# Cross-attention, differential attention, then a ternary-weight GELU feed-forward with quantized output

A Trainium2 kernel in raw Bass, and a series of changes to it. Each change is traced through the code, then its result is given.

The kernel is one block of five engine programs that share fixed SBUF buffers and the eight PSUM banks. `tile_a` handles the cross-attention for each of eight token tiles: the tensor engine transposes and multiplies, the scalar and vector engines empty the banks, and the sync engine loads most inputs. A batch norm and a two-pass `hb` loop follow, then eight attention heads; during the heads the vector engine also turns weight tiles into ternary tiles in `ternary`, and the scalar engine counts their non-zero entries in `count`. The last phases are the feed-forward and the quantized output. Order between engines comes from counted semaphores, with most wait values computed from the loop indices; `Own.done` makes the vector engine wait for each instruction passed to it.

## The inputs

The reference program's inputs, by name, type and shape:

~~~text
x: float32 [16, 64, 1024]
ctx_2048: float32 [16, 1601, 1024]
L0_xattn_conv_w: float32 [64, 64]
L0_xattn_conv_b: float32 [64]
L0_xattn_bn_gamma: float32 [64]
L0_xattn_bn_beta: float32 [64]
L0_attn_Wq: float32 [1024, 1024]
L0_attn_Wk: float32 [1024, 1024]
L0_attn_Wv: float32 [1024, 1024]
L0_attn_Wo: float32 [1024, 1024]
L0_attn_lambda_q1: float32 [64]
L0_attn_lambda_k1: float32 [64]
L0_attn_lambda_q2: float32 [64]
L0_attn_lambda_k2: float32 [64]
L0_attn_g: float32 [128]
L0_ffn_W1: float32 [4096, 1024]
L0_ffn_b1: float32 [4096]
L0_ffn_W2: float32 [1024, 4096]
L0_ffn_b2: float32 [1024]
~~~

## The kernel

This version passes the check below. Parts that the changes do not touch are left out, as marked.

~~~python
from contextlib import ExitStack
import math
import numpy as np
import concourse.bass as bass
from concourse import mybir
F32 = mybir.dt.float32
F16 = mybir.dt.float16
ALU = mybir.AluOpType
ACT = mybir.ActivationFunctionType
AX = mybir.AxisListType
RED = bass.bass_isa.ReduceOp
P = 128
B, C, N = 16, 64, 1024
M = 1601
NT = B * C // P
NC = N // P
BANK = 512
G = (M + BANK - 1) // BANK
MT = (M + P - 1) // P
TAIL = M - (MT - 1) * P
STEPS = 4 * (G - 1) + 1
UNITS = 60
USES = UNITS // 4
H = 8
D = 64
HID = 4096
HC = HID // P
WT = HID * N // P // 1024
EPS = 1e-5
LAMBDA_INIT = 0.8 - 0.6 * math.exp(-0.3 * 12)
X_SCALE = 1024.0
H_RANGE = 32000.0
ROUND = 1.5 * 2.0 ** 23
QMAX = 7.0
C_ID, C_PAIR, C_MASK, C_ONE, C_W = 0, P, 2 * P, 2 * P + D, 2 * P + D + P
def constants():
    c = np.zeros((P, C_W), np.float32)
    i = np.arange(P)
    c[:, C_ID:C_ID + P] = np.eye(P)
    c[:, C_PAIR:C_PAIR + P] = 0.5 * (i[:, None] % C == i[None, :] % C)
    c[:, C_MASK:C_MASK + D] = np.where(np.arange(D)[None, :] <= i[:, None] % C, 0.0, -1e30)
    c[:, C_ONE:C_ONE + P] = 1.0
    return c
def build(nc, x, ctx, conv_wT, conv_b, bn_gamma, bn_beta, wqkv, wo, lambdas, g_in, w1t, b1, w2t, b2, consts, out):
    with ExitStack() as stack:
        sem = lambda name: stack.enter_context(nc.semaphore(name))
        BASE = nc.sbuf_base + (-nc.sbuf_base) % 32
        def sb(name, shape, at, dt=F32):
            return nc.alloc_sbuf_tensor_at(name, shape, dt, offset=BASE + at)
        KB = 1024
# ... lines 51 to 84 left out
        def small(name, shape):
            n = 4 * int(np.prod(shape[1:]))
            t = sb(name, shape, at[0])
            at[0] += n + (-n) % 32
            return t
# ... lines 90 to 117 left out
        ps = stack.enter_context(nc.psum_tensor("ps", [P, 8 * BANK], F32))
        bank = lambda k, n=BANK: ps[:, k * BANK:k * BANK + n]
        s_dram = nc.dram_tensor("s_dram", [NT, P, N], F32).ap()
        t1_dram = nc.dram_tensor("t1_dram", [N, HID], F16).ap()
        t2_dram = nc.dram_tensor("t2_dram", [HID, N], F16).ap()
# ... lines 123 to 127 left out
        t1_v = t1_dram.rearrange("(c p) (h f) -> h p c f", p=P, f=P)
        t2_v = t2_dram.rearrange("(h p) n -> h p n", p=P)
        flat = lambda a: a.rearrange("p a n -> p (a n)")
        flat4 = lambda a: a.rearrange("p a b n -> p (a b n)")
        def pick(t, i):
            return t[:, bass.ds(i, 1), :].rearrange("p a n -> p (a n)")
        passed = sem("passed")
        cst_in, x0_in, x_in = sem("cst_in"), sem("x0_in"), sem("x_in")
        ctx_in = [sem(f"ctx_in{g}") for g in range(G)]
        w_in = [sem(f"w_in{i}") for i in range(2)]
        w_used = sem("w_used")
        vec = sem("vec")
        var_ready, root_ready = sem("var_ready"), sem("root_ready")
        x1s_ready, s_ready, s_stored = sem("x1s_ready"), sem("s_ready"), sem("s_stored")
        tr_ready = sem("tr_ready")
        tr_free = [sem(f"tr_free{k}") for k in range(4)]
        e_done = sem("e_done")
        nmax_ready, exp_done, attn_ready = sem("nmax_ready"), sem("exp_done"), sem("attn_ready")
        pv_done = sem("pv_done")
        xr_act, xr_dve = sem("xr_act"), sem("xr_dve")
        cv_done, cv_free = sem("cv_done"), sem("cv_free")
        bn_st, bn_part, bn_avg, bn_ready = sem("bn_st"), sem("bn_part"), sem("bn_avg"), sem("bn_ready")
        wmax_ready, wmax_all, s_in = sem("wmax_ready"), sem("wmax_all"), sem("s_in")
        relu_done, xs_ready = sem("relu_done"), sem("xs_ready")
        x2_tr, x2_act, x2_dve = sem("x2_tr"), sem("x2_act"), sem("x2_dve")
        wqkv_in = [sem(f"wqkv_in{i}") for i in range(3)]
        wo_in = sem("wo_in")
# ... lines 155 to 159 left out
        a_out = [sem("a_act"), sem("a_dve")]
        oT_out = [sem("oT_act"), sem("oT_dve")]
        sh_ready, p_ready, a_ready = sem("sh_ready"), sem("p_ready"), sem("a_ready")
        sq_done, on_ready = sem("sq_done"), sem("on_ready")
        lam_ready, lam_exp, tz = sem("lam_ready"), sem("lam_exp"), sem("tz")
        w2_in = [sem(f"w2_in{i}") for i in range(2)]
        t_ready, t_counted = sem("t_ready"), sem("t_counted")
        t_stored = [sem(f"t_stored{i}") for i in range(2)]
        pr_done, x3_done, x3_tr, x3_hi, x3_lo = sem("pr_done"), sem("x3_done"), sem("x3_tr"), sem("x3_hi"), sem("x3_lo")
        tot_ready, tot_sum, al_ready = sem("tot_ready"), sem("tot_sum"), sem("al_ready")
        bmax_ready, bmax_all = sem("bmax_ready"), sem("bmax_all")
        t_in = [sem(f"t_in{k}") for k in range(4)]
        b2_in = sem("b2_in")
        h_done, g_ready, h_high, h_ready = sem("h_done"), sem("g_ready"), sem("h_high"), sem("h_ready")
        t2_used, y_done, y_out, y_max, y_all = sem("t2_used"), sem("y_done"), sem("y_out"), sem("y_max"), sem("y_all")
        z_ready, q_ready, d_vec, out_stored = sem("z_ready"), sem("q_ready"), sem("d_vec"), sem("out_stored")
        def apart(eng):
            eng.sem_inc(passed, 1)
        class Own:
            def __init__(self, eng, s, start=0):
                self.eng, self.s, self.start, self.n = eng, s, start, 0
            def done(self, ins):
                ins.then_inc(self.s, 1)
                self.n += 1
                self.eng.wait_ge(self.s, self.start + self.n)
        block = stack.enter_context(nc.Block())
        @block.sync
        def _(sp):
            sp.dma_start(tok[:, 0, :], x_v[:, 0, :]).then_inc(x0_in, 16)
            sp.dma_start(cst[:, :], consts).then_inc(cst_in, 16)
            def load_ctx(p, g):
                t0, nt = 4 * g, (4 if g < G - 1 else 1)
                for b in range(2):
                    src = ctx[bass.ds(2 * p + b, 1), t0 * P:min(M, (t0 + nt) * P), :]
                    if nt > 1:
                        sp.dma_start(ctx_sb[:, b, t0:t0 + nt, :], src.rearrange("a (t p) n -> p (a t) n", p=P))\
                          .then_inc(ctx_in[g], 16)
                    else:
                        sp.dma_start(ctx_sb[0:TAIL, b, t0, :], src.rearrange("a p n -> p (a n)"))\
                          .then_inc(ctx_in[g], 16)
            load_ctx(0, 0)
            for b in range(2):
                r = slice(C * b, C * b + C)
                sp.dma_start(conv_bd[r, r], conv_wT).then_inc(cst_in, 16)
                for i, a in enumerate((conv_b, bn_gamma, bn_beta)):
                    sp.dma_start(cols[r, i:i + 1], a.rearrange("(p a) -> p a", a=1)).then_inc(cst_in, 16)
            sp.dma_start(cols[:, 3:4], g_in.rearrange("(p a) -> p a", a=1)).then_inc(cst_in, 16)
            sp.dma_start(b1_sb[:, :], b1).then_inc(cst_in, 16)
            sp.dma_start(lam_sb[:, 0:4 * D], lambdas.partition_broadcast(P)).then_inc(cst_in, 16)
            sp.dma_start(tok[:, 1:NT, :], x_v[:, 1:NT, :]).then_inc(x_in, 16)
            for g in range(1, G):
# ... lines 211 to 217 left out
            sp.dma_start(xo[:, :, :], s_dram.rearrange("t p n -> p t n")).then_inc(s_in, 16)
            sp.wait_ge(e_done, STEPS * NT)
            for i in range(3):
                sp.dma_start(wqkv_sb[:, i], wqkv[0, :, i]).then_inc(wqkv_in[i], 16)
            sp.wait_ge(w_used, 2 * WT)
            def load_w2(h, i):
                sp.dma_start(w_buf[:, i % 2, :], pick(w_v[i // 4], 4 * h + i % 4)).then_inc(w2_in[i % 2], 16)
# ... lines 225 to 229 left out
            def refill(h, last):
                for i in range(8):
# ... lines 232 to 238 left out
                          .then_inc(wqkv_in[1], 16)
                    if i == 7 and not last:
                        sp.wait_ge(v_done, 2 * h + 2)
                        sp.dma_start(wqkv_sb[:, 2], wqkv[bass.ds(h + 1, 1), :, 2].rearrange("a p c f -> p (a c) f"))\
                          .then_inc(wqkv_in[2], 16)
                    sp.wait_ge(t_ready, 8 * h + i + 1)
                    apart(sp)
                    if i < 6:
                        load_w2(h, i + 2)
                    elif not last:
                        load_w2(h + 1, i - 6)
                    sp.dma_start(pick(t_v[i // 4], 4 * h + i % 4), t_out[:, i % 2, :]).then_inc(t_stored[i % 2], 16)
            with sp.Fori(0, H - 1) as h:
                refill(h, False)
            refill(H - 1, True)
            for i in range(2):
                sp.wait_ge(t_stored[i], 16 * WT)
            sp.wait_ge(t_counted, 2 * WT)
            sp.wait_ge(x3_tr, 2 * NT)
            for k in range(4):
# ... lines 259 to 274 left out
            for k in range(4):
                if k < 3:
                    sp.wait_ge(t2_used, HC + k - 3)
                else:
                    sp.wait_ge(y_done, 8)
                sp.dma_start(t_buf[:, k, :], t2_v[k]).then_inc(t_in[k], 16)
# ... lines 281 to 290 left out
        def _(pool):
            for b in range(2):
                pool.memset(conv_bd[C * b:C * b + C, C * (1 - b):C * (1 - b) + C], 0.0).then_inc(tz, 1)
            pool.wait_ge(wmax_ready, 2)
            pool.partition_all_reduce(thr[:, 0, :], thr[:, 1, :], P, RED.max).then_inc(wmax_all, 1)
            pool.wait_ge(bmax_ready, 1)
            pool.partition_all_reduce(al[:, 0:1], al[:, 1:2], P, RED.max).then_inc(bmax_all, 1)
            pool.wait_ge(y_max, 1)
            pool.partition_all_reduce(ym[:, 17:18], ym[:, 16:17], P, RED.max).then_inc(y_all, 1)
        @block.scalar
        def _(act):
            A = act.activation
            def sqrt(n, view=slice(0, NT)):
                act.wait_ge(var_ready, n)
                A(rs[:, 1, view], rs[:, 0, view], ACT.Sqrt).then_inc(root_ready, 1)
            def load_w(p, i):
                act.dma_start(w_buf[:, i % 2, :], pick(w_v[i // 4], 4 * p + i % 4)).then_inc(w_in[i % 2], 16)
# ... lines 308 to 310 left out
            for k in range(2):
                act.wait_ge(tr_ready, k + 1)
                A(flat(x1T[:, 2 * k:2 * k + 2, :]), bank(4 + k, 2 * P), ACT.Copy).then_inc(tr_free[k], 1)
            sqrt(2, slice(1, NT))
            def tile_a(p, last):
                for s in range(STEPS):
                    if s != 1:
                        act.wait_ge(e_done, STEPS * p + max(s - 1, 0))
                    for k in range(2):
                        n = BANK if s < STEPS - 1 else 4 * TAIL
                        act.wait_ge(tr_ready, UNITS * p + (4 + 4 * s + k + 1))
                        A(ctxT[:, s % 2, k, 0:n], bank(4 + k, n), ACT.Copy).then_inc(tr_free[k], 1)
                    if 2 <= s < 10:
                        i = s - 2
                        if not (last and i >= 6):
                            act.wait_ge(w_used, 8 * p + (i + 1))
                            load_w(p + (i + 2) // 8, (i + 2) % 8)
                    if s == 10 and not last:
                        act.wait_ge(s_ready, p + 2)
                        act.dma_start(s_dram[bass.ds(p + 1, 1)].rearrange("a p n -> p (a n)"), s_buf[:, :])\
                           .then_inc(s_stored, 16)
                act.wait_ge(nmax_ready, p + 1)
                A(prob[:, :], ps[:, 0:M], ACT.Exp, bias=nmx[:, 0:1], accum_out=zs[:, 0:1]).then_inc(exp_done, 1)
                act.wait_ge(pv_done, G * p + G)
                A(xr_sb[:, 0:BANK], bank(0), ACT.Copy).then_inc(xr_act, 1)
                if not last:
                    for k in range(2):
                        act.wait_ge(tr_ready, UNITS * p + (4 + 56 + k + 1))
                        A(flat(x1T[:, 2 * k:2 * k + 2, :]), bank(4 + k, 2 * P), ACT.Copy).then_inc(tr_free[k], 1)
# ... lines 340 to 348 left out
            def norm_half(hb):
                for k in range(4):
                    t = 4 * hb + k
                    A(pick(tok, t), pick(tok, t), ACT.Relu, bias=bnm[:, 7:8], scale=bnm[:, 6:7]).then_inc(relu_done, 1)
                act.wait_ge(var_ready, hb + 4)
                A(rs[:, 1, 0:4], rs[:, 0, 0:4], ACT.Sqrt).then_inc(root_ready, 1)
                for k in range(4):
                    act.wait_ge(x2_tr, 8 * hb + (2 * k + 1))
                    apart(act)
                    A(x2T[:, 0:4, bass.ds(P * (4 * hb + k), P)], bank(4 + 2 * (k % 2)).rearrange("p (c n) -> p c n", n=P),
                      ACT.Copy).then_inc(x2_act, 1)
            with act.Fori(0, 2) as hb:
                norm_half(hb)
            def count(h, i):
                act.wait_ge(t_counted, 8 * h + i)
                act.wait_ge(t_ready, 8 * h + i + 1)
                A(o_cnt[:, :], t_out[:, i % 2, :], ACT.Square, accum_out=wacc[:, i // 4, 1, i % 4:i % 4 + 1])\
                    .then_inc(t_counted, 1)
            def finish(h):
                act.wait_ge(at_done, 2 * h - 1)
                A(flat(aT[:, 0:4, :]), bank(6), ACT.Copy).then_inc(a_out[0], 1)
                act.wait_ge(o_done, h)
                A(flat(o_sq[:, :, :]), ps[:, 4 * BANK:6 * BANK], ACT.Square).then_inc(sq_done, 1)
                act.wait_ge(var_ready, h + 5)
                A(rs[:, 1, :], rs[:, 0, :], ACT.Sqrt).then_inc(root_ready, 1)
            def put_oT(h):
                act.wait_ge(ot_done, 2 * h - 1)
                apart(act)
                A(pick(oT, h - 1)[:, 0:BANK], bank(6), ACT.Copy, scale=cols[:, 3:4]).then_inc(oT_out[0], 1)
            def exps(h):
                act.wait_ge(sh_ready, h + 1)
                A(flat4(sm[:, :, :, :]), flat4(sm[:, :, :, :]), ACT.Exp, scale=float(D) ** -0.5).then_inc(p_ready, 1)
            def head(h, first):
                count(h, 0)
# ... lines 383 to 410 left out
            act.wait_ge(al_ready, 1)
            act.sem_inc(g_ready, 8)
            with act.Fori(0, HC // 4) as i:
                for k in range(4):
                    for j in range(2):
                        n = 2 * k + j
                        act.wait_ge(h_done, 8 * i + (n + 1))
                        act.wait_ge(h_ready, 8 * i + (n + 1))
                        apart(act)
                        A(g_buf[:, j, :], bank(n), ACT.Gelu, bias=b1_sb[:, bass.ds(4 * i + k, 1)],
                          scale=al[:, 2:3]).then_inc(g_ready, 1)
            act.wait_ge(d_vec, 2)
            for t in range(NT):
                A(y[:, t, :], y[:, t, :], ACT.Copy, scale=ym[:, 20:21], bias=ROUND).then_inc(z_ready, 1)
        @block.tensor
        def _(pe):
            mm = pe.matmul
            def put_x1T(ready, free):
                pe.wait_ge(x1s_ready, ready)
                for k in range(4):
                    if free is not None:
                        pe.wait_ge(tr_free[k], free)
                    for j in range(2):
                        c = 2 * k + j
                        ins = pe.transpose(bank(4 + k)[:, j * P:j * P + P], x1s[:, c * P:c * P + P], ident)
                    ins.then_inc(tr_ready, 1)
            pe.wait_ge(cst_in, 16 * 12)
            pe.wait_ge(tz, 2)
            put_x1T(1, None)
            def transposes(p, s):
# ... lines 441 to 443 left out
                for k in range(4):
                    pe.wait_ge(tr_free[k], USES * p + (1 + s))
                    b = k % 2
                    for i in range(4):
                        if s < STEPS - 1:
                            c = 2 * j + k // 2
                            ins = pe.transpose(bank(4 + k)[:, i * P:i * P + P],
                                               ctx_sb[:, b, 4 * g + i, c * P:c * P + P], ident)
                        else:
                            c = 4 * (k // 2) + i
                            ins = pe.transpose(bank(4 + k)[:, i * TAIL:i * TAIL + TAIL],
                                               ctx_sb[0:TAIL, b, MT - 1, c * P:c * P + P], ident[0:TAIL, 0:TAIL])
                    ins.then_inc(tr_ready, 1)
            def energies(p, s):
                g, j = divmod(s, 4)
                if s == 8:
                    pe.wait_ge(cv_free, 2 * p)
                for k in range(4):
                    pe.wait_ge(tr_free[k], USES * p + (2 + s))
                if s < STEPS - 1:
                    for i in range(2):
                        c = 2 * j + i
                        for b in range(2):
                            ins = mm(bank(g)[C * b:C * b + C, :], x1T[:, c, C * b:C * b + C],
                                     ctxT[:, s % 2, 2 * i + b, :], start=(c == 0), stop=(c == NC - 1))
                else:
                    for c in range(NC):
                        for b in range(2):
                            ins = mm(bank(g)[C * b:C * b + C, 0:TAIL], x1T[:, c, C * b:C * b + C],
                                     ctxT[:, s % 2, 2 * (c // 4) + b, (c % 4) * TAIL:(c % 4 + 1) * TAIL],
                                     start=(c == 0), stop=(c == NC - 1))
                ins.then_inc(e_done, 1)
            def tile_a(p, last):
                for s in range(STEPS + 1):
                    if s < STEPS:
                        transposes(p, s)
                    if s > 0:
                        energies(p, s - 1)
                pe.wait_ge(attn_ready, p + 1)
                for k in range(4):
                    pe.wait_ge(tr_free[k], USES * p + (1 + STEPS))
                    for i in range(4 if k < 3 else 1):
                        m0 = (4 * k + i) * P
                        n = min(P, M - m0)
                        ins = pe.transpose(bank(4 + k)[0:n, i * P:i * P + P], prob[:, m0:m0 + n], ident)
                    ins.then_inc(tr_ready, 1)
                for mt in range(MT):
                    if mt % 4 == 0:
                        pe.wait_ge(tr_free[mt // 4], USES * p + (2 + STEPS))
                    n = P if mt < MT - 1 else TAIL
                    for hf in range(2):
                        for b in range(2):
                            ins = mm(bank(hf)[C * b:C * b + C, :], attnT[0:n, mt, C * b:C * b + C],
                                     ctx_sb[0:n, b, mt, hf * BANK:hf * BANK + BANK], start=(mt == 0), stop=(mt == MT - 1))
                    if mt % 4 == 3 or mt == MT - 1:
                        ins.then_inc(pv_done, 1)
                if not last:
                    put_x1T(p + 2, USES * p + (2 + STEPS))
                for hf, s in enumerate((xr_act, xr_dve)):
                    pe.wait_ge(s, p + 1)
                    mm(bank(2 + hf), conv_bd[:, :], xr_sb[:, hf * BANK:hf * BANK + BANK], start=True, stop=True)\
                        .then_inc(cv_done, 1)
# ... lines 506 to 510 left out
            with pe.Fori(0, 2) as hb:
                for k in range(4):
                    pe.wait_ge(xs_ready, 4 * hb + (k + 1))
                    for j in range(2):
                        if k >= 2:
                            pe.wait_ge(x2_act if j == 0 else x2_dve, 4 * hb + (k - 1))
                        elif k < 2:
                            pe.wait_ge(x2_act if j == 0 else x2_dve, 4 * hb + 0)
                        for i in range(4):
                            c = 4 * j + i
                            ins = pe.transpose(bank(4 + 2 * (k % 2) + j)[:, i * P:i * P + P],
                                               xs[:, k % 2, c * P:c * P + P], ident)
                        ins.then_inc(x2_tr, 1)
            pe.wait_ge(x2_act, NT)
            pe.wait_ge(x2_dve, NT)
            def proj_T(h, w, w_sem, b0, done, frees):
                pe.wait_ge(w_sem, 16 * h + 16)
                for s, n in frees:
                    pe.wait_ge(s, n)
                for hf in range(2):
                    for c in range(NC):
                        ins = mm(bank(b0 + hf), wqkv_sb[:, w, c, :], x2T[:, c, hf * BANK:hf * BANK + BANK],
                                 start=(c == 0), stop=(c == NC - 1))
                    ins.then_inc(done, 1)
            def finish(h):
                pe.wait_ge(a_ready, 2 * h)
                for j in range(2):
                    pe.wait_ge(oT_out[j], h - 1)
                    for i in range(4):
                        ins = pe.transpose(bank(6 + j)[:, i * P:i * P + P], a_bd[:, 4 * j + i, :], ident)
                    ins.then_inc(at_done, 1)
                for j in range(2):
                    pe.wait_ge(a_out[j], h)
                    pe.wait_ge(v_out[j], h)
                    for i in range(4):
                        t = 4 * j + i
                        ins = mm(bank(4 + j)[:, i * P:i * P + P], aT[:, t, :], v_sb[:, t, :], start=True, stop=True)
                ins.then_inc(o_done, 1)
            def put_oT(h):
                pe.wait_ge(on_ready, h)
                for j in range(2):
                    for i in range(4):
                        ins = pe.transpose(bank(6 + j)[:, i * P:i * P + P], o_n[:, 4 * j + i, :], ident)
                    ins.then_inc(ot_done, 1)
            def head(h, first):
                proj_T(h, 0, wqkv_in[0], 0, q_done, [] if first else [(v_out[0], h), (v_out[1], h)])
                proj_T(h, 1, wqkv_in[1], 2, k_done, [] if first else [(k_out[0], h), (k_out[1], h)])
                if not first:
                    finish(h)
# ... lines 560 to 566 left out
                                     start=(c == 0), stop=(c == NC - 1))
                    ins.then_inc(v_done, 1)
                if not first:
                    put_oT(h)
                for j in range(2):
                    pe.wait_ge(k_out[j], h + 1)
                apart(pe)
                for t in range(NT):
                    for b in range(2):
                        for u in range(2):
                            tk = slice(t * P + C * b, t * P + C * b + C)
                            ins = mm(bank(4 + u)[C * b:C * b + C, t * D:t * D + D], qT[D * u:D * u + D, tk],
                                     kT[D * u:D * u + D, tk], start=True, stop=True)
# ... lines 580 to 587 left out
            pe.wait_ge(wo_in, 16)
            pe.wait_ge(oT_out[0], H)
            pe.wait_ge(oT_out[1], H)
            pe.wait_ge(al_ready, 1)
            for t in range(NT + 1):
# ... lines 593 to 650 left out
        def _(dve):
            V = dve
            def inverse_root(own, v, root, inv, tmp):
                own.done(V.reciprocal(inv, root))
                own.done(V.tensor_tensor(tmp, inv, inv, ALU.mult))
                own.done(V.tensor_tensor(tmp, tmp, v, ALU.mult))
                own.done(V.tensor_scalar(tmp, tmp, -0.5, 1.5, ALU.mult, ALU.add))
                own.done(V.tensor_tensor(inv, inv, tmp, ALU.mult))
            own = Own(V, vec)
            def first_stats(t):
                for j in range(2):
                    own.done(V.bn_stats(st[:, j, :], tok[:, t, j * BANK:j * BANK + BANK]))
                own.done(V.bn_aggr(mv[:, t, :], st[:, 0:2, :]))
            def make_x1(o, t, n, first=False):
                apart(V)
                o.done(V.tensor_copy(cur[:, 0:1], mv[:, bass.ds(t, 1), 0:1].rearrange("p a n -> p (a n)")))
                apart(V)
                o.done(V.tensor_copy(cur[:, 1:2], rs[:, 2, bass.ds(t, 1)]))
                V.tensor_scalar(x1s[:, :], pick(tok, t), cur[:, 0:1], cur[:, 1:2], ALU.subtract, ALU.mult)\
                    .then_inc(x1s_ready, 1)
                V.wait_ge(x1s_ready, n)
                if not first:
                    V.wait_ge(s_stored, 16 * (n - 1))
                V.tensor_tensor(s_buf[:, :], pick(tok, t), x1s[:, :], ALU.add).then_inc(s_ready, 1)
                V.wait_ge(s_ready, n)
                apart(V)
                o.done(V.tensor_copy(pick(tok, t), x1s[:, :]))
            V.wait_ge(x0_in, 16)
            first_stats(0)
            V.tensor_scalar(rs[:, 0, 0:1], mv[:, 0, 1:2], EPS, None, ALU.add).then_inc(var_ready, 1)
            V.wait_ge(root_ready, 1)
            inverse_root(own, rs[:, 0, 0:1], rs[:, 1, 0:1], rs[:, 2, 0:1], t8[:, 0:1])
# ... lines 683 to 692 left out
            VEC0 = own.n
            VEC_A = 20
            V.wait_ge(cst_in, 16 * 12)
            def tile_a(p, last):
                o = Own(V, vec, VEC_A * p + VEC0)
                for s in range(STEPS):
                    if s != 1:
                        V.wait_ge(e_done, STEPS * p + max(s - 1, 0))
                    for k in range(2, 4):
                        n = BANK if s < STEPS - 1 else 4 * TAIL
                        V.wait_ge(tr_ready, UNITS * p + (4 + 4 * s + k + 1))
                        V.tensor_copy(ctxT[:, s % 2, k, 0:n], bank(4 + k, n)).then_inc(tr_free[k], 1)
                    if 1 <= s <= 8:
                        i = s - 1
                        V.wait_ge(w_in[i % 2], 64 * p + 16 * (i // 2 + 1))
                        V.tensor_reduce(wmx[:, i // 4, bass.ds(4 * p + i % 4, 1)], w_buf[:, i % 2, :], AX.X, ALU.max,
                                        apply_absolute_value=True).then_inc(w_used, 1)
                    if s == 3 and not last:
                        make_x1(o, p + 1, p + 2)
                    if s in (5, 9, 12):
                        g = (s - 5) // 4 if s < 12 else 2
                        V.wait_ge(e_done, STEPS * p + 4 * (g + 1))
                        o.done(V.tensor_reduce(mx4[:, g:g + 1], bank(g), AX.X, ALU.max))
                V.wait_ge(e_done, STEPS * p + STEPS)
                o.done(V.tensor_reduce(mx4[:, 3:4], bank(3, TAIL), AX.X, ALU.max))
                V.tensor_reduce(nmx[:, :], mx4[:, :], AX.X, ALU.max, negate=True).then_inc(nmax_ready, 1)
                V.wait_ge(exp_done, p + 1)
                o.done(V.reciprocal(cs[:, 0:1], zs[:, :]))
                V.tensor_scalar(prob[:, :], prob[:, :], cs[:, 0:1], None, ALU.mult).then_inc(attn_ready, 1)
                for k in range(4):
                    n, nt = (P, 4) if k < 3 else (TAIL, 1)
                    V.wait_ge(tr_ready, UNITS * p + (4 + 52 + k + 1))
                    t = bank(4 + k)[0:n, 0:nt * P].rearrange("p (t c) -> p t c", c=C)
                    c = cs[0:n, 8 * k:8 * k + 2 * nt]
                    o.done(V.tensor_reduce(c, t, AX.X, ALU.add))
                    o.done(V.tensor_scalar(c, c, 1e-9, None, ALU.add))
                    o.done(V.reciprocal(c, c))
                    V.tensor_tensor(attnT[0:n, 4 * k:4 * k + nt, :].rearrange("p t (b c) -> p (t b) c", c=C), t,
                                    c.unsqueeze(2).broadcast_to([n, 2 * nt, C]), ALU.mult).then_inc(tr_free[k], 1)
                V.wait_ge(pv_done, G * p + G)
                V.tensor_copy(xr_sb[:, BANK:2 * BANK], bank(1)).then_inc(xr_dve, 1)
                if not last:
                    for k in range(2, 4):
                        V.wait_ge(tr_ready, UNITS * p + (4 + 56 + k + 1))
                        V.tensor_copy(flat(x1T[:, 2 * k:2 * k + 2, :]), bank(4 + k, 2 * P)).then_inc(tr_free[k], 1)
                for hf in range(2):
                    V.wait_ge(cv_done, 2 * p + (hf + 1))
                    tt = pick(tok, p)[:, hf * BANK:hf * BANK + BANK]
                    V.scalar_tensor_tensor(tt, bank(2 + hf), cols[:, 0:1], tt, ALU.add, ALU.subtract).then_inc(cv_free, 1)
                    V.wait_ge(cv_free, 2 * p + (hf + 1))
                    apart(V)
                    V.bn_stats(bn[:, bass.ds(p, 1), hf, :].rearrange("p a n -> p (a n)"), tt).then_inc(bn_st, 1)
                if not last:
                    assert o.n == VEC_A, o.n
                return o
            with V.Fori(0, NT - 1) as p:
                tile_a(p, False)
# ... lines 750 to 757 left out
            for i in range(2):
                V.tensor_reduce(thr[:, 1, i:i + 1], wmx[:, i, :], AX.X, ALU.max).then_inc(wmax_ready, 1)
            V.wait_ge(bn_avg, 1)
            own.done(V.tensor_copy(bnm[:, 2:4], bank(0, 2)))
# ... lines 762 to 770 left out
            L = 4 * D
# ... lines 772 to 778 left out
            own.done(V.memset(a_bd[:, :, :], 0.0))
            V.tensor_reduce(al[:, 1:2], b1_sb[:, :], AX.X, ALU.max, apply_absolute_value=True).then_inc(bmax_ready, 1)
            V.wait_ge(s_in, 16)
            VEC1 = own.start + own.n
            VEC_N = 21
            with V.Fori(0, 2) as hb:
                o = Own(V, vec, VEC_N * hb + VEC1)
                for k in range(4):
                    t = 4 * hb + k
                    V.wait_ge(relu_done, 4 * hb + (k + 1))
                    o.done(V.tensor_tensor(pick(xo, t), pick(xo, t), pick(tok, t), ALU.add))
                    for j in range(2):
                        apart(V)
                        o.done(V.bn_stats(st[:, j, :], pick(xo, t)[:, j * BANK:j * BANK + BANK]))
                    apart(V)
                    o.done(V.bn_aggr(mv[:, k, :], st[:, 0:2, :]))
                V.tensor_scalar(rs[:, 0, 0:4], mv[:, 0:4, 1], EPS, None, ALU.add).then_inc(var_ready, 1)
                V.wait_ge(root_ready, hb + 4)
                inverse_root(o, rs[:, 0, 0:4], rs[:, 1, 0:4], rs[:, 2, 0:4], t8[:, 0:4])
                for k in range(5):
                    if k < 4:
                        if k >= 2:
                            V.wait_ge(x2_tr, 8 * hb + (2 * k - 2))
                        V.tensor_scalar(xs[:, k % 2, :], pick(xo, 4 * hb + k), mv[:, k, 0:1], rs[:, 2, k:k + 1],
                                        ALU.subtract, ALU.mult).then_inc(xs_ready, 1)
                    if k >= 1:
                        V.wait_ge(x2_tr, 8 * hb + 2 * k)
                        apart(V)
                        V.tensor_copy(x2T[:, 4:8, bass.ds(P * (4 * hb + k - 1), P)],
                                      bank(5 + 2 * ((k - 1) % 2)).rearrange("p (c n) -> p c n", n=P)).then_inc(x2_dve, 1)
                assert o.n == VEC_N, o.n
            VEC2 = VEC1 + 2 * VEC_N
            def ternary(o, h, i):
                m = i // 4
                V.wait_ge(w2_in[i % 2], 64 * h + 16 * (i // 2 + 1))
                t = t_out[:, i % 2, :]
                if i >= 2:
                    V.wait_ge(t_stored[i % 2], 64 * h + 16 * (i // 2))
                    V.wait_ge(t_counted, 8 * h + (i - 1))
                else:
                    V.wait_ge(t_stored[i % 2], 64 * h + 0)
                    V.wait_ge(t_counted, 8 * h + 0)
                o.done(V.tensor_scalar(t, w_buf[:, i % 2, :], thr[:, 2, m:m + 1], None, ALU.is_lt))
                o.done(V.scalar_tensor_tensor(t, w_buf[:, i % 2, :], thr[:, 1, m:m + 1], t, ALU.is_gt, ALU.subtract))
                V.wait_ge(t_ready, 8 * h + i)
                V.scalar_tensor_tensor(w_junk[:, :], w_buf[:, i % 2, :], 1.0, t, ALU.mult, ALU.mult,
                                       accum_out=wacc[:, m, 0, i % 4:i % 4 + 1]).then_inc(t_ready, 1)
            def finish(o, h):
                V.wait_ge(at_done, 2 * h)
                V.tensor_copy(flat(aT[:, 4:8, :]), bank(7)).then_inc(a_out[1], 1)
                V.wait_ge(sq_done, h)
                o.done(V.tensor_reduce(t8[:, :], o_sq[:, :, :], AX.X, ALU.add))
                V.tensor_scalar(rs[:, 0, :], t8[:, :], 1.0 / P, EPS, ALU.mult, ALU.add).then_inc(var_ready, 1)
                V.wait_ge(root_ready, h + 5)
                inverse_root(o, rs[:, 0, :], rs[:, 1, :], rs[:, 2, :], t8[:, :])
                V.tensor_tensor(o_n[:, :, :], ps[:, 4 * BANK:6 * BANK].rearrange("p (t n) -> p t n", n=P),
                                rs[:, 2, :].unsqueeze(2).broadcast_to([P, NT, P]), ALU.mult).then_inc(on_ready, 1)
            def put_oT(h):
                V.wait_ge(ot_done, 2 * h)
                V.tensor_scalar(pick(oT, h - 1)[:, BANK:2 * BANK], bank(7), cols[:, 3:4], None, ALU.mult)\
                    .then_inc(oT_out[1], 1)
            def softmax(o, h, first):
                V.wait_ge(s_done, h + 1)
# ... lines 842 to 846 left out
                o.done(V.tensor_tensor(s3, ps[:, 4 * BANK:6 * BANK].rearrange("p (a s) -> p a s", s=D), mask, ALU.add))
                o.done(V.tensor_reduce(sx[:, 0, :], s3, AX.X, ALU.max))
                V.tensor_tensor(s3, s3, wide(sx[:, 0, :]), ALU.subtract).then_inc(sh_ready, 1)
                V.wait_ge(p_ready, h + 1)
# ... lines 851 to 857 left out
            def head(h, first):
                o = Own(V, vec, VEC2 if first else VEC_HF * (h - 1) + (VEC2 + VEC_H))
                ternary(o, h, 0)
                ternary(o, h, 1)
# ... lines 862 to 875 left out
                softmax(o, h, first)
                V.wait_ge(t_counted, 8 * h + 8)
                V.wait_ge(t_ready, 8 * h + 8)
                o.done(V.tensor_reduce(t8[:, 0:4], wacc[:, :, :, :].rearrange("p m k i -> p (m k) i"), AX.X, ALU.add))
                o.done(V.tensor_tensor(wtot[:, :], wtot[:, :], t8[:, 0:4], ALU.add))
                return o.n
            VEC_H = 16 + 6 + 2
            VEC_HF = VEC_H + 6
# ... lines 884 to 886 left out
            own = Own(V, vec, VEC2 + VEC_H + VEC_HF * (H - 1))
            V.sem_inc(tot_ready, 1)
            finish(own, H)
            put_oT(H)
            V.wait_ge(tot_sum, 1)
            own.done(V.tensor_copy(wtot[:, :], bank(3, 4)))
            own.done(V.tensor_scalar(ym[:, 0:4], wtot[:, :], 1.0, None, ALU.max))
            own.done(V.reciprocal(ym[:, 4:8], ym[:, 0:4]))
            own.done(V.tensor_tensor(ym[:, 8:9], wtot[:, 0:1], ym[:, 5:6], ALU.mult))
            own.done(V.tensor_tensor(ym[:, 9:10], wtot[:, 2:3], ym[:, 7:8], ALU.mult))
            V.wait_ge(bmax_all, 1)
            own.done(V.tensor_scalar(al[:, 4:5], ym[:, 8:9], float(N), al[:, 0:1], ALU.mult, ALU.add))
            own.done(V.tensor_scalar(al[:, 4:5], al[:, 4:5], 1e-20, 1.0 / H_RANGE, ALU.max, ALU.mult))
            own.done(V.reciprocal(al[:, 3:4], al[:, 4:5]))
            own.done(V.tensor_tensor(al[:, 5:6], al[:, 4:5], ym[:, 9:10], ALU.mult))
            V.tensor_scalar(al[:, 2:3], ym[:, 8:9], 1.0 / X_SCALE, None, ALU.mult).then_inc(al_ready, 1)
            for t in range(NT + 1):
# ... lines 904 to 919 left out
                if t >= 1:
                    for j in range(2):
                        V.wait_ge(x3_hi, 2 * (t - 1) + j + 1)
                        c = slice(4 * j, 4 * j + 4)
                        V.tensor_tensor(x3l[:, c, P * (t - 1):P * t],
                                        bank(4 + 2 * ((t - 1) % 2) + j).rearrange("p (c n) -> p c n", n=P),
                                        x3h[:, c, P * (t - 1):P * t], ALU.subtract).then_inc(x3_lo, 1)
            V.sem_inc(h_ready, 2)
            with V.Fori(0, HC // 4) as i:
                for k in range(4):
# ... lines 930 to 939 left out
            for q in range(2):
                for b in range(8):
# ... lines 942 to 947 left out
                    own.done(V.tensor_reduce(ym[:, 8 * q + b:8 * q + b + 1], yh, AX.X, ALU.max, apply_absolute_value=True))
            V.tensor_reduce(ym[:, 16:17], ym[:, 0:16], AX.X, ALU.max).then_inc(y_max, 1)
            V.wait_ge(y_all, 1)
            d = Own(V, d_vec)
# ... lines 952 to 958 left out
_INS = ("x", "ctx", "conv_wT", "conv_b", "bn_gamma", "bn_beta", "wqkv", "wo", "lambdas", "g", "w1t", "b1", "w2t", "b2",
        "consts")
def kernel(x, ctx_2048, L0_xattn_conv_w, L0_xattn_conv_b, L0_xattn_bn_gamma, L0_xattn_bn_beta, L0_attn_Wq, L0_attn_Wk,
# ... lines 962 to 977 left out
    aps = [nc.dram_tensor(f"in_{n}", arrays[f"in_{n}"].shape, mybir.dt.from_np(arrays[f"in_{n}"].dtype),
                          kind="ExternalInput").ap() for n in _INS]
    out = nc.dram_tensor("out", (B * C, N), F32, kind="ExternalOutput").ap()
# ... lines 981 to 984 left out
~~~

## The check

Each version is built for the chip and then run in the instruction-level simulator with its race detector on. The run must end, and the outputs must be finite and agree with the reference within bounds. A version can fail by a data race (a PSUM bank conflict among them), a semaphore race, a deadlock, NaN or inf, wrong values, a read of memory that it has not written, or a refusal by the build. The simulator fills memory that was never written with NaN and refuses most reads of bytes that still belong to an earlier tile.

## Change 1, to the kernel above

~~~diff
--- before.py
+++ after.py
@@ -131,7 +131,6 @@
         flat4 = lambda a: a.rearrange("p a b n -> p (a b n)")
         def pick(t, i):
             return t[:, bass.ds(i, 1), :].rearrange("p a n -> p (a n)")
-        passed = sem("passed")
         cst_in, x0_in, x_in = sem("cst_in"), sem("x0_in"), sem("x_in")
         ctx_in = [sem(f"ctx_in{g}") for g in range(G)]
         w_in = [sem(f"w_in{i}") for i in range(2)]
@@ -174,7 +173,7 @@
         t2_used, y_done, y_out, y_max, y_all = sem("t2_used"), sem("y_done"), sem("y_out"), sem("y_max"), sem("y_all")
         z_ready, q_ready, d_vec, out_stored = sem("z_ready"), sem("q_ready"), sem("d_vec"), sem("out_stored")
         def apart(eng):
-            eng.sem_inc(passed, 1)
+            eng.wait_ge(cst_in, 16 * 12)
         class Own:
             def __init__(self, eng, s, start=0):
                 self.eng, self.s, self.start, self.n = eng, s, start, 0
@@ -242,7 +241,6 @@
                         sp.dma_start(wqkv_sb[:, 2], wqkv[bass.ds(h + 1, 1), :, 2].rearrange("a p c f -> p (a c) f"))\
                           .then_inc(wqkv_in[2], 16)
                     sp.wait_ge(t_ready, 8 * h + i + 1)
-                    apart(sp)
                     if i < 6:
                         load_w2(h, i + 2)
                     elif not last:
@@ -820,7 +818,6 @@
                     V.wait_ge(t_counted, 8 * h + 0)
                 o.done(V.tensor_scalar(t, w_buf[:, i % 2, :], thr[:, 2, m:m + 1], None, ALU.is_lt))
                 o.done(V.scalar_tensor_tensor(t, w_buf[:, i % 2, :], thr[:, 1, m:m + 1], t, ALU.is_gt, ALU.subtract))
-                V.wait_ge(t_ready, 8 * h + i)
                 V.scalar_tensor_tensor(w_junk[:, :], w_buf[:, i % 2, :], 1.0, t, ALU.mult, ALU.mult,
                                        accum_out=wacc[:, m, 0, i % 4:i % 4 + 1]).then_inc(t_ready, 1)
             def finish(o, h):
~~~

The change deletes semaphore `passed`, makes `apart` a wait for `cst_in` to reach `16 * 12`, and drops `apart(sp)` from `refill` and the `t_ready` wait before the last instruction of `ternary`. Two things are to be checked: whether every engine that calls `apart` finds `cst_in` able to reach `16 * 12`, and whether successive writes of `w_junk` in `ternary` are ordered by the waits that remain.

`cst_in` is raised by 16 by each of twelve DMAs of the sync engine: one for `consts`, four in each of two trips over `b`, then `g_in`, `b1` and `lambdas`. That is 1 + 8 + 3 = 12, so it reaches 192, which is `16 * 12`. Only other DMA starts, such as those of `load_ctx(0, 0)`, stand in front of them. The scalar, tensor and vector engines that call `apart` therefore wait for loads that depend on none of them.

In `ternary`, the `w_junk` write of `i = 0` is followed by the two `o.done` instructions of `i = 1`. They are numbers 3 and 4 of the head, and `vec` must reach start + 3 and start + 4 before `w_junk` is written again. The Trainium skill's page "VectorE: DVE Perf Modes" states that a semaphore or one intervening Vector instruction removes the read-after-write hazard between neighbours on this engine; between these two writes both are present. The engine's queue is in order, so `vec` at start + 3 shows complete an instruction taken after the first write. Across heads, `V.wait_ge(t_ready, 8 * h + 8)` covers the last write. In `refill`, `sp.wait_ge(t_ready, 8 * h + i + 1)` still precedes `load_w2(h, i + 2)`.

Verdict: it passes the check.

Result: the version passed the check.

## Change 2, on top of change 1

~~~diff
--- before.py
+++ after.py
@@ -241,6 +241,7 @@
                         sp.dma_start(wqkv_sb[:, 2], wqkv[bass.ds(h + 1, 1), :, 2].rearrange("a p c f -> p (a c) f"))\
                           .then_inc(wqkv_in[2], 16)
                     sp.wait_ge(t_ready, 8 * h + i + 1)
+                    apart(sp)
                     if i < 6:
                         load_w2(h, i + 2)
                     elif not last:
@@ -358,7 +359,6 @@
             with act.Fori(0, 2) as hb:
                 norm_half(hb)
             def count(h, i):
-                act.wait_ge(t_counted, 8 * h + i)
                 act.wait_ge(t_ready, 8 * h + i + 1)
                 A(o_cnt[:, :], t_out[:, i % 2, :], ACT.Square, accum_out=wacc[:, i // 4, 1, i % 4:i % 4 + 1])\
                     .then_inc(t_counted, 1)
~~~

The change puts `apart(sp)`, a wait on `cst_in`, back after the `t_ready` wait in `refill`, and removes the wait on `t_counted` at the head of `count`. Two things are to be checked: whether each write of `o_cnt` in `count` is ordered after the one before it, and whether the `t_counted` value awaited in `ternary` shows that the slot of `t_out` has been read.

`count` writes all of `o_cnt[:, :]` and now has one wait, `act.wait_ge(t_ready, 8 * h + i + 1)`. Take h = 0. `ternary(o, 0, 0)` raises `t_ready` to 1, and `count(0, 0)` starts. `ternary(o, 0, 1)` takes the `else` branch, whose `V.wait_ge(t_counted, 8 * h + 0)` asks for 0, so it raises `t_ready` to 2 whether or not `count(0, 0)` has ended. `count(0, 1)` passes its wait and writes `o_cnt` again. The Trainium skill's page "ScalarE: Activation LUTs" states that back-to-back ACTIVATEs overlap by about 93 ns, so program order does not separate the two writes.

For `i >= 2`, `ternary` waits for `t_counted` at `8 * h + (i - 1)`. Counts 0 to i - 2 make i - 1 increments, so the number stands for the reader of slot `i % 2` of `t_out`. It reaches two counts back, and never to the neighbouring one.

The wait on `cst_in` in `refill` concerns loads only. The sums go to separate columns of `wacc`, so they do not overwrite each other, but the two `o_cnt` writes race under the check.

Verdict: it fails with a data race.

Result: the version failed with a data race.

~~~text
RaceCondition: Single-core race (core 0)
WRITE(o_cnt_101) without proper synchronization with prior op WRITE(o_cnt_101) which is Activation instruction #335, but this WRITE is only synchronized with Activation instructions through #332.
Prior Instruction I-992 : ACT Activation wait:S[t_ready]>=1 out=[dt.float16@o_cnt_101_set:[[1024, 128], [1, 1024]], dt.float32@wacc_98_set+4:[[16, 128], [1, 1]]] in=[dt.float16@t_out_72_set:[[2048, 128], [1, 1024]], 0, 1, 0] func=ActivationFunctionType.Square  update:S[t_counted]++1
Current Instruction I-994 : ACT Activation wait:S[t_ready]>=2 out=[dt.float16@o_cnt_101_set:[[1024, 128], [1, 1024]], dt.float32@wacc_98_set+5:[[16, 128], [1, 1]]] in=[dt.float16@t_out_72_set+1024:[[2048, 128], [1, 1024]], 0, 1, 0] func=ActivationFunctionType.Square  update:S[t_counted]++1
~~~

## Change 3, on top of change 1

~~~diff
--- before.py
+++ after.py
@@ -172,8 +172,6 @@
         h_done, g_ready, h_high, h_ready = sem("h_done"), sem("g_ready"), sem("h_high"), sem("h_ready")
         t2_used, y_done, y_out, y_max, y_all = sem("t2_used"), sem("y_done"), sem("y_out"), sem("y_max"), sem("y_all")
         z_ready, q_ready, d_vec, out_stored = sem("z_ready"), sem("q_ready"), sem("d_vec"), sem("out_stored")
-        def apart(eng):
-            eng.wait_ge(cst_in, 16 * 12)
         class Own:
             def __init__(self, eng, s, start=0):
                 self.eng, self.s, self.start, self.n = eng, s, start, 0
@@ -352,13 +350,11 @@
                 A(rs[:, 1, 0:4], rs[:, 0, 0:4], ACT.Sqrt).then_inc(root_ready, 1)
                 for k in range(4):
                     act.wait_ge(x2_tr, 8 * hb + (2 * k + 1))
-                    apart(act)
                     A(x2T[:, 0:4, bass.ds(P * (4 * hb + k), P)], bank(4 + 2 * (k % 2)).rearrange("p (c n) -> p c n", n=P),
                       ACT.Copy).then_inc(x2_act, 1)
             with act.Fori(0, 2) as hb:
                 norm_half(hb)
             def count(h, i):
-                act.wait_ge(t_counted, 8 * h + i)
                 act.wait_ge(t_ready, 8 * h + i + 1)
                 A(o_cnt[:, :], t_out[:, i % 2, :], ACT.Square, accum_out=wacc[:, i // 4, 1, i % 4:i % 4 + 1])\
                     .then_inc(t_counted, 1)
@@ -371,7 +367,6 @@
                 A(rs[:, 1, :], rs[:, 0, :], ACT.Sqrt).then_inc(root_ready, 1)
             def put_oT(h):
                 act.wait_ge(ot_done, 2 * h - 1)
-                apart(act)
                 A(pick(oT, h - 1)[:, 0:BANK], bank(6), ACT.Copy, scale=cols[:, 3:4]).then_inc(oT_out[0], 1)
             def exps(h):
                 act.wait_ge(sh_ready, h + 1)
@@ -414,7 +409,6 @@
                         n = 2 * k + j
                         act.wait_ge(h_done, 8 * i + (n + 1))
                         act.wait_ge(h_ready, 8 * i + (n + 1))
-                        apart(act)
                         A(g_buf[:, j, :], bank(n), ACT.Gelu, bias=b1_sb[:, bass.ds(4 * i + k, 1)],
                           scale=al[:, 2:3]).then_inc(g_ready, 1)
             act.wait_ge(d_vec, 2)
@@ -568,7 +562,6 @@
                     put_oT(h)
                 for j in range(2):
                     pe.wait_ge(k_out[j], h + 1)
-                apart(pe)
                 for t in range(NT):
                     for b in range(2):
                         for u in range(2):
@@ -660,9 +653,7 @@
                     own.done(V.bn_stats(st[:, j, :], tok[:, t, j * BANK:j * BANK + BANK]))
                 own.done(V.bn_aggr(mv[:, t, :], st[:, 0:2, :]))
             def make_x1(o, t, n, first=False):
-                apart(V)
                 o.done(V.tensor_copy(cur[:, 0:1], mv[:, bass.ds(t, 1), 0:1].rearrange("p a n -> p (a n)")))
-                apart(V)
                 o.done(V.tensor_copy(cur[:, 1:2], rs[:, 2, bass.ds(t, 1)]))
                 V.tensor_scalar(x1s[:, :], pick(tok, t), cur[:, 0:1], cur[:, 1:2], ALU.subtract, ALU.mult)\
                     .then_inc(x1s_ready, 1)
@@ -671,7 +662,6 @@
                     V.wait_ge(s_stored, 16 * (n - 1))
                 V.tensor_tensor(s_buf[:, :], pick(tok, t), x1s[:, :], ALU.add).then_inc(s_ready, 1)
                 V.wait_ge(s_ready, n)
-                apart(V)
                 o.done(V.tensor_copy(pick(tok, t), x1s[:, :]))
             V.wait_ge(x0_in, 16)
             first_stats(0)
@@ -738,7 +728,6 @@
                     tt = pick(tok, p)[:, hf * BANK:hf * BANK + BANK]
                     V.scalar_tensor_tensor(tt, bank(2 + hf), cols[:, 0:1], tt, ALU.add, ALU.subtract).then_inc(cv_free, 1)
                     V.wait_ge(cv_free, 2 * p + (hf + 1))
-                    apart(V)
                     V.bn_stats(bn[:, bass.ds(p, 1), hf, :].rearrange("p a n -> p (a n)"), tt).then_inc(bn_st, 1)
                 if not last:
                     assert o.n == VEC_A, o.n
@@ -786,9 +775,7 @@
                     V.wait_ge(relu_done, 4 * hb + (k + 1))
                     o.done(V.tensor_tensor(pick(xo, t), pick(xo, t), pick(tok, t), ALU.add))
                     for j in range(2):
-                        apart(V)
                         o.done(V.bn_stats(st[:, j, :], pick(xo, t)[:, j * BANK:j * BANK + BANK]))
-                    apart(V)
                     o.done(V.bn_aggr(mv[:, k, :], st[:, 0:2, :]))
                 V.tensor_scalar(rs[:, 0, 0:4], mv[:, 0:4, 1], EPS, None, ALU.add).then_inc(var_ready, 1)
                 V.wait_ge(root_ready, hb + 4)
@@ -801,7 +788,6 @@
                                         ALU.subtract, ALU.mult).then_inc(xs_ready, 1)
                     if k >= 1:
                         V.wait_ge(x2_tr, 8 * hb + 2 * k)
-                        apart(V)
                         V.tensor_copy(x2T[:, 4:8, bass.ds(P * (4 * hb + k - 1), P)],
                                       bank(5 + 2 * ((k - 1) % 2)).rearrange("p (c n) -> p c n", n=P)).then_inc(x2_dve, 1)
                 assert o.n == VEC_N, o.n
~~~

The change deletes `apart` with its remaining calls on the scalar, tensor and vector engines, and removes the wait on `t_counted` at the head of `count`. Two things are to be checked: whether each instruction that followed an `apart`, such as `bn_stats` on `pick(xo, t)`, is still ordered after the writes it reads, and whether successive writes of `o_cnt` in `count` are ordered.

In the version it starts from, `apart` waits for `cst_in`, which the constant loads raise. `bn_stats` reads `pick(xo, t)`, written by a `tensor_tensor` inside `o.done`, and `done` waits for `vec` to count that instruction. `bn_aggr` follows two `bn_stats` waited for in the same way. The copy into `pick(tok, t)` stands behind `V.wait_ge(s_ready, n)`, the `bn_stats` of `tile_a` behind `cv_free`, and both `x2T` copies behind `x2_tr`. `put_oT` on the scalar engine reads `cols[:, 3:4]`; as to the load of that column, its `ot_done` comes from the tensor engine, which waits for `cst_in` before its first transpose. The `Gelu` reads the loaded `b1_sb` behind `al_ready`, which comes from the vector engine after its own wait for `cst_in`. In the lines printed, the first place holds.

`count(0, 0)` and `count(0, 1)` both write the whole of `o_cnt`. The second is let through by `t_ready` at 2, which `ternary(o, 0, 1)` sets. That call asks `t_counted` for `8 * h + 0`, which is 0, so it does not depend on `count(0, 0)`. No wait in this chain shows the first write complete, and the two writes race. Their sums land in `wacc` columns 0 and 1 and do not overwrite each other.

Verdict: it fails with a data race.

Result: the version failed with a data race.

~~~text
RaceCondition: Single-core race (core 0)
WRITE(o_cnt_101) without proper synchronization with prior op WRITE(o_cnt_101) which is Activation instruction #335, but this WRITE is only synchronized with Activation instructions through #332.
Prior Instruction I-972 : ACT Activation wait:S[t_ready]>=1 out=[dt.float16@o_cnt_101_set:[[1024, 128], [1, 1024]], dt.float32@wacc_98_set+4:[[16, 128], [1, 1]]] in=[dt.float16@t_out_72_set:[[2048, 128], [1, 1024]], 0, 1, 0] func=ActivationFunctionType.Square  update:S[t_counted]++1
Current Instruction I-974 : ACT Activation wait:S[t_ready]>=2 out=[dt.float16@o_cnt_101_set:[[1024, 128], [1, 1024]], dt.float32@wacc_98_set+5:[[16, 128], [1, 1]]] in=[dt.float16@t_out_72_set+1024:[[2048, 128], [1, 1024]], 0, 1, 0] func=ActivationFunctionType.Square  update:S[t_counted]++1
~~~

## Change 4, to the kernel above

~~~diff
--- before.py
+++ after.py
@@ -788,9 +788,7 @@
                     V.wait_ge(relu_done, 4 * hb + (k + 1))
                     o.done(V.tensor_tensor(pick(xo, t), pick(xo, t), pick(tok, t), ALU.add))
                     for j in range(2):
-                        apart(V)
                         o.done(V.bn_stats(st[:, j, :], pick(xo, t)[:, j * BANK:j * BANK + BANK]))
-                    apart(V)
                     o.done(V.bn_aggr(mv[:, k, :], st[:, 0:2, :]))
                 V.tensor_scalar(rs[:, 0, 0:4], mv[:, 0:4, 1], EPS, None, ALU.add).then_inc(var_ready, 1)
                 V.wait_ge(root_ready, hb + 4)
@@ -803,7 +801,6 @@
                                         ALU.subtract, ALU.mult).then_inc(xs_ready, 1)
                     if k >= 1:
                         V.wait_ge(x2_tr, 8 * hb + 2 * k)
-                        apart(V)
                         V.tensor_copy(x2T[:, 4:8, bass.ds(P * (4 * hb + k - 1), P)],
                                       bank(5 + 2 * ((k - 1) % 2)).rearrange("p (c n) -> p c n", n=P)).then_inc(x2_dve, 1)
                 assert o.n == VEC_N, o.n
@@ -820,7 +817,6 @@
                     V.wait_ge(t_counted, 8 * h + 0)
                 o.done(V.tensor_scalar(t, w_buf[:, i % 2, :], thr[:, 2, m:m + 1], None, ALU.is_lt))
                 o.done(V.scalar_tensor_tensor(t, w_buf[:, i % 2, :], thr[:, 1, m:m + 1], t, ALU.is_gt, ALU.subtract))
-                V.wait_ge(t_ready, 8 * h + i)
                 V.scalar_tensor_tensor(w_junk[:, :], w_buf[:, i % 2, :], 1.0, t, ALU.mult, ALU.mult,
                                        accum_out=wacc[:, m, 0, i % 4:i % 4 + 1]).then_inc(t_ready, 1)
             def finish(o, h):
~~~

The change removes the three `apart(V)` calls from the vector engine's two-pass `hb` loop and the `t_ready` wait before the last instruction of `ternary`. Two things are to be checked: whether successive writes of `w_junk` in `ternary` are ordered by the waits that remain, and whether `bn_stats` on `pick(xo, t)` is ordered after the `tensor_tensor` that writes it.

In `ternary`, two instructions precede each `w_junk` write, both through `o.done`. In a head, `i = 0` uses numbers 1 and 2 and then writes `w_junk`; `i = 1` uses 3 and 4, waits for `vec` at start + 3 and start + 4, and only then writes `w_junk` again. The Trainium skill's page "VectorE: DVE Perf Modes" states that an intervening Vector instruction, or a semaphore, clears the read-after-write hazard between instructions of this engine, and two waited-for instructions lie between the writes. The engine's queue is in order, so their completion shows the earlier write complete too. From one head to the next, `V.wait_ge(t_ready, 8 * h + 8)` stands after all eight.

`apart` here is `eng.sem_inc(passed, 1)`, an increment that holds nothing back. The `tensor_tensor` that writes `pick(xo, t)` goes through `o.done`, so `bn_stats` follows a wait on its completion, and `bn_aggr` follows waits on both `bn_stats`. The pass still makes 4 × 4 + 5 = 21 counted instructions, which is `VEC_N`. The `x2T` copy keeps `V.wait_ge(x2_tr, 8 * hb + 2 * k)`, the second of the two transpose increments of tile k - 1.

Verdict: it passes the check.

Result: the version passed the check.
